# A change to a kernel

A Trainium2 kernel in Tile. Each change is traced through the code before it is run; then its result is given, and at the end why.

## The reference

~~~python
import numpy as np
import jax
import jax.numpy as jnp
def _softmax(x, axis=-1):
    return jax.nn.softmax(x, axis=axis)
def _gelu(x):
    return jax.nn.gelu(x, approximate=True)
def _silu(x):
    return jax.nn.silu(x)
def _sigmoid(x):
    return jax.nn.sigmoid(x)
def _layernorm(x, axis=-1, eps=1e-05):
    m = jnp.mean(x, axis=axis, keepdims=True)
    v = jnp.var(x, axis=axis, keepdims=True)
    return (x - m) / jnp.sqrt(v + eps)
def _scatter_add(tgt, idx, src, axis=0):
    return tgt.at[idx].add(src)
def _segment_sum(src, seg, n):
    return jax.ops.segment_sum(src, seg, n)
kernel_name = 'mk_adaln_ffn_d1_seqx_r2_a35757'
def setup_inputs(seed: int=0):
    np.random.seed(seed)
    _w = jnp.asarray
    def _rec_inputs():
        import jax
        import jax.numpy as jnp
        _rk = jax.random.key(seed)
        x = 0.5 + 0.2887 * jax.random.normal(jax.random.fold_in(_rk, 1), (8, 1024, 512), jnp.float32)
        _lenS = 1024 - jax.random.randint(jax.random.fold_in(_rk, 7), (8,), 0, max(1, 1024 // 4) + 1, jnp.int32)
        _lenS2 = 1024 - jax.random.randint(jax.random.fold_in(_rk, 8), (8,), 0, max(1, 1024 // 4) + 1, jnp.int32)
        condB_zX = jax.random.uniform(jax.random.fold_in(_rk, 11), (8,), jnp.float32, 0.0, 0.983423)
        condB_zY = jax.random.uniform(jax.random.fold_in(_rk, 12), (8,), jnp.float32, 0.0, 0.979075)
        condB_zR = jax.random.uniform(jax.random.fold_in(_rk, 13), (8,), jnp.float32, 0.0, 0.9968)
        return (x, condB_zX, condB_zY, condB_zR)
    x, condB_zX, condB_zY, condB_zR = _rec_inputs()
    def _L0_cond_setup():
        import jax, jax.numpy as jnp
        import numpy as np
        key = jax.random.key(seed)
        k1, k2, k3, k4 = jax.random.split(key, 4)
        B, H, W = (64, 512, 512)
        return {'y': jax.random.uniform(k1, (B, H, W), dtype=jnp.float32), 'zX': jax.random.uniform(k2, (B, 1), dtype=jnp.float32), 'zY': jax.random.uniform(k3, (B, 1), dtype=jnp.float32), 'zR': jax.random.uniform(k4, (B, 1), dtype=jnp.float32), 'dx': 1, 'dy': 1}
    _L0_cond_all = _L0_cond_setup()
    _L0_cond_in = {k: v for k, v in _L0_cond_all.items() if k in ()}
    del _L0_cond_all
    def _L0_ffn_setup():
        import jax, jax.numpy as jnp
        import numpy as np
        LORA_DIM = 16
        LORA_TOKEN_INDEX = 1
        B, S, D, H = (4, 1024, 512, 2048)
        key = jax.random.key(seed)
        ks = jax.random.split(key, 6)
        x = jax.random.normal(ks[0], (B, S, D), dtype=jnp.float32)
        W1 = jax.random.normal(ks[1], (H, D), dtype=jnp.float32) * 0.02
        b1 = jnp.zeros((H,), dtype=jnp.float32)
        W2 = jax.random.normal(ks[2], (D, H), dtype=jnp.float32) * 0.02
        b2 = jnp.zeros((D,), dtype=jnp.float32)
        scale = jnp.asarray(0.001, dtype=jnp.float32)
        return {'x': x, 'W1': W1, 'b1': b1, 'W2': W2, 'b2': b2, 'scale': scale}
    _L0_ffn_all = _L0_ffn_setup()
    _L0_ffn_in = {k: v for k, v in _L0_ffn_all.items() if k in ('W1', 'b1', 'W2', 'b2', 'scale')}
    del _L0_ffn_all
    return {'x': x, 'condB_zX': condB_zX, 'condB_zY': condB_zY, 'condB_zR': condB_zR, 'L0_ffn_W1': _L0_ffn_in['W1'], 'L0_ffn_b1': _L0_ffn_in['b1'], 'L0_ffn_W2': _L0_ffn_in['W2'], 'L0_ffn_b2': _L0_ffn_in['b2'], 'L0_ffn_scale': _L0_ffn_in['scale']}
def reference(x, condB_zX, condB_zY, condB_zR, L0_ffn_W1, L0_ffn_b1, L0_ffn_W2, L0_ffn_b2, L0_ffn_scale):
    import jax
    import jax.numpy as jnp
    def _L0_cond_ref(y, zX, zY, zR, dx, dy):
        import jax, jax.numpy as jnp
        import numpy as np
        yp_x = jnp.pad(y, ((0, 0), (0, 0), (1, 1)), mode='reflect')
        lap_x = (yp_x[:, :, :-2] - 2.0 * y + yp_x[:, :, 2:]) / (dx * dx)
        yp_y = jnp.pad(y, ((0, 0), (1, 1), (0, 0)), mode='reflect')
        lap_y = (yp_y[:, :-2, :] - 2.0 * y + yp_y[:, 2:, :]) / (dy * dy)
        du_dt = zX[:, :, None] * lap_x + zY[:, :, None] * lap_y + zR[:, :, None] * y * (1.0 - y)
        return du_dt
    def _L0_ffn_ref(x, W1, b1, W2, b2, scale):
        import jax, jax.numpy as jnp
        import numpy as np
        LORA_DIM = 16
        LORA_TOKEN_INDEX = 1
        B, S, D, H = (4, 1024, 512, 2048)
        Bx, Sx, Dx = x.shape
        Hx = W1.shape[0]
        lt = jax.lax.dynamic_slice_in_dim(x, LORA_TOKEN_INDEX, LORA_DIM, axis=1)
        even = lt[:, ::2, :]
        odd = lt[:, 1::2, :]
        m1 = (even[:, :4, :, None] * odd[:, :4, None, :]).reshape(Bx, Hx, Dx)
        m2 = (even[:, 4:, :, None] * odd[:, 4:, None, :]).reshape(Bx, Dx, Hx)
        h = jnp.einsum('bsd,hd->bsh', x, W1) + scale * jnp.einsum('bsd,bhd->bsh', x, m1) + b1
        h = jax.nn.gelu(h, approximate=False)
        out = jnp.einsum('bsh,oh->bso', h, W2) + scale * jnp.einsum('bsh,boh->bso', h, m2) + b2
        return out
    x = x + _L0_ffn_ref(_L0_cond_ref(x, condB_zX[:, None], condB_zY[:, None], condB_zR[:, None], 1, 1), L0_ffn_W1, L0_ffn_b1, L0_ffn_W2, L0_ffn_b2, L0_ffn_scale)
    return x
_drawn_inputs = setup_inputs
def setup_inputs(seed=0):
    import zlib
    import numpy as np
    out = dict(_drawn_inputs(seed))
    spreads = {'L0_ffn_b1': (0.0, 0.1), 'L0_ffn_b2': (0.0, 0.1)}
    factors = {'condB_zR': 3.461}
    for name, (base, spread) in spreads.items():
        noise = np.random.default_rng([zlib.crc32(name.encode()), seed]).standard_normal(out[name].shape)
        drawn = base * np.exp(spread * noise) if base else spread * noise
        out[name] = jnp.asarray(drawn.astype(out[name].dtype))
    for name, factor in factors.items():
        out[name] = (out[name] * factor).astype(out[name].dtype)
    return out
~~~

## The kernel

This version passes the check below.

~~~python
from contextlib import ExitStack
import concourse.bass as bass
import concourse.tile as tile
from concourse import mybir
from concourse._compat import with_exitstack
F32 = mybir.dt.float32
F32R = mybir.dt.float32r
AF = mybir.ActivationFunctionType
ALU = mybir.AluOpType
@with_exitstack
def kernel_body(
    ctx: ExitStack,
    tc: tile.TileContext,
    x: bass.AP,
    zx: bass.AP,
    zy: bass.AP,
    zr: bass.AP,
    w1: bass.AP,
    b1: bass.AP,
    w2: bass.AP,
    b2: bass.AP,
    scale: bass.AP,
    out: bass.AP,
):
    nc = tc.nc
    P = 128
    NB, S, D = x.shape
    H = w1.shape[0]
    NQ = H // D
    NT = 8 * NQ
    LA = 2
    const = ctx.enter_context(tc.tile_pool(name="const", bufs=1))
    xin = ctx.enter_context(tc.tile_pool(name="xin", bufs=1))
    tmp = ctx.enter_context(tc.tile_pool(name="tmp", bufs=6))
    stg = ctx.enter_context(tc.tile_pool(name="stg", bufs=5))
    ytp = ctx.enter_context(tc.tile_pool(name="ytp", bufs=2))
    ring = ctx.enter_context(tc.tile_pool(name="ring", bufs=4))
    gp = ctx.enter_context(tc.tile_pool(name="gp", bufs=3))
    ep = ctx.enter_context(tc.tile_pool(name="ep", bufs=2))
    accp = ctx.enter_context(tc.tile_pool(name="accp", bufs=2))
    ps_h = ctx.enter_context(tc.tile_pool(name="ps_h", bufs=4, space=bass.MemoryType.PSUM))
    ps_o = ctx.enter_context(tc.tile_pool(name="ps_o", bufs=1, space=bass.MemoryType.PSUM))
    w1b = const.tile([P, 4, NQ, 4, P], F32, name="w1b")
    w2b = const.tile([P, NQ, 4, D], F32, name="w2b")
    b2bc = const.tile([P, D], F32, name="b2bc")
    b1t = const.tile([P, 32], F32, name="b1t")
    zxs = const.tile([P, NB], F32, name="zxs")
    zys = const.tile([P, NB], F32, name="zys")
    zrs = const.tile([P, NB], F32, name="zrs")
    nzr = const.tile([P, NB], F32, name="nzr")
    k0s = const.tile([P, NB], F32, name="k0s")
    scl = const.tile([P, 1], F32, name="scl")
    xt = x.tensor
    ot = out.tensor
    def bcast(ap, n):
        return bass.AP(ap.tensor, 0, [[0, P], [1, n]])
    xtiles = {}
    def load_x(b, blk):
        X = xin.tile([P, 18, 130], F32, name="X")
        xtiles[b, blk] = X
        for g in range(4):
            c0 = 1 if g == 0 else 0
            c1 = 129 if g == 3 else 130
            col = 128 * g - 1 + c0
            lo, hi = 32 * g, 32 * g + 32
            row = S * b + 512 * blk - 1
            def src(r, npart, nrow, s0=0):
                off = (row + 16 * s0 + r) * D + col
                return bass.AP(xt, off, [[16 * D, npart], [D, nrow], [1, c1 - c0]])
            if b == 0 and blk == 0:
                nc.sync.dma_start(X[lo:hi, 1:18, c0:c1], src(1, 32, 17))
                nc.sync.dma_start(X[lo + 1 : hi, 0:1, c0:c1], src(0, 31, 1, 1))
            elif b == NB - 1 and blk == 1:
                nc.sync.dma_start(X[lo:hi, 0:17, c0:c1], src(0, 32, 17))
                nc.sync.dma_start(X[lo : hi - 1, 17:18, c0:c1], src(17, 31, 1))
            else:
                nc.sync.dma_start(X[lo:hi, :, c0:c1], src(0, 32, 18))
            if blk == 0:
                nc.gpsimd.tensor_copy(X[lo : lo + 1, 0, c0:c1], X[lo : lo + 1, 2, c0:c1])
            else:
                nc.sync.dma_start(
                    X[hi - 1 : hi, 17:18, c0:c1],
                    bass.AP(xt, (S * b + S - 2) * D + col, [[D, 1], [D, 1], [1, c1 - c0]]),
                )
        nc.gpsimd.tensor_copy(X[0:32, :, 0:1], X[0:32, :, 2:3])
        nc.gpsimd.tensor_copy(X[96:128, :, 129:130], X[96:128, :, 127:128])
    acc = {}
    def load_acc(b, blk):
        A = accp.tile([P, 4, D], F32, name="A")
        acc[b, blk] = A
        for jl in range(4):
            nc.sync.dma_start(
                A[32 * jl : 32 * jl + 32, :, :],
                bass.AP(xt, (S * b + 512 * blk + jl) * D, [[16 * D, 32], [4 * D, 4], [1, D]]),
            )
        for n in range(4):
            nc.gpsimd.tensor_tensor(A[:, n, :], A[:, n, :], b2bc, ALU.add)
    def store_acc(b, blk):
        A = acc.pop((b, blk))
        for jl in range(4):
            nc.sync.dma_start(
                bass.AP(ot, (S * b + 512 * blk + jl) * D, [[16 * D, 32], [4 * D, 4], [1, D]]),
                A[32 * jl : 32 * jl + 32, :, :],
            )
    def prep_w(q):
        A = accp.tile([P, 16, P], F32, name="A")
        B = accp.tile([P, 16, P], F32, name="A")
        for g in range(4):
            gs_ = slice(32 * g, 32 * g + 32)
            nc.sync.dma_start(
                A[gs_], bass.AP(w1.tensor, q * D * D + P * g, [[D, 32], [32 * D, 16], [1, P]])
            )
        for g in range(4):
            gs_ = slice(32 * g, 32 * g + 32)
            nc.sync.dma_start(
                B[gs_], bass.AP(w2.tensor, q * D + P * g, [[H, 32], [32 * H, 16], [1, P]])
            )
        for k in range(4):
            nc.vector.transpose(
                w1b[:, :, q, :, 32 * k : 32 * k + 32].rearrange("p d h c -> p h d c"),
                A[:, 4 * k : 4 * k + 4, :].rearrange("p h (d c) -> p h d c", d=4),
            )
        for k in range(4):
            nc.vector.transpose(
                w2b[:, q, :, P * k : P * k + P].rearrange("p f (k s) -> p k f s", k=4),
                B[:, 4 * k : 4 * k + 4, :].rearrange("p k (f c) -> p k f c", f=4),
            )
    stash = {}
    osc = {}
    stage = {}
    def chunk(b, blk, n):
        X = xtiles[b, blk]
        r = 4 * n + 1
        xc = X[:, r : r + 4, 1:129]
        ta = tmp.tile([P, 4, P], F32, name="t")
        tb = tmp.tile([P, 4, P], F32, name="t")
        tcc = tmp.tile([P, 4, P], F32, name="t")
        y = tmp.tile([P, 4, P], F32, name="t")
        nc.scalar.activation(
            tcc, xc, AF.Identity, bias=k0s[:, b : b + 1], scale=nzr[:, b : b + 1]
        )
        nc.vector.tensor_tensor(ta, X[:, r : r + 4, 0:128], X[:, r : r + 4, 2:130], ALU.add)
        nc.vector.tensor_tensor(
            tb, X[:, r - 1 : r + 3, 1:129], X[:, r + 1 : r + 5, 1:129], ALU.add
        )
        nc.vector.tensor_tensor(tcc, tcc, xc, ALU.mult)
        nc.vector.scalar_tensor_tensor(ta, ta, zxs[:, b : b + 1], tcc, ALU.mult, ALU.add)
        nc.vector.scalar_tensor_tensor(y, tb, zys[:, b : b + 1], ta, ALU.mult, ALU.add)
        st = stg.tile([P, 4, P], F32, name="st")
        stage[b, blk, n] = st
        nc.vector.transpose(
            st.rearrange("p f (j s) -> p j f s", j=4), y.rearrange("p j (f c) -> p j f c", f=4)
        )
        if blk == 0:
            if n == 0:
                stash[b] = ep.tile([P, 8, P], F32, name="stash")
                osc[b] = ep.tile([P, 4, 8], F32, name="osc")
            nc.scalar.activation(
                stash[b][:, 2 * n : 2 * n + 2, :], y[:, 1:4:2, :], AF.Copy, scale=scl[:, 0:1]
            )
            o = osc[b]
            if n == 0:
                nc.scalar.copy(o[:, :, 0:1], st[:, :, 64:65])
                nc.scalar.copy(o[:, :, 7:8], st[:, :, 1:2])
            else:
                nc.scalar.copy(o[:, :, 2 * n - 1 : 2 * n + 1], st[:, :, 0:65:64])
    yt = {}
    def split_y(b, blk, n):
        if n == 0:
            yt[b, blk] = (
                ytp.tile([P, 4, 512], F32R, name="yhi"),
                ytp.tile([P, 4, 512], F32R, name="ylo"),
            )
        yh, yl = yt[b, blk]
        st = stage.pop((b, blk, n))
        cs = slice(128 * n, 128 * n + 128)
        nc.scalar.copy(yh[:, :, cs], st)
        nc.vector.tensor_tensor(yl[:, :, cs], st, yh[:, :, cs].bitcast(F32), ALU.subtract)
    evs = {}
    def bcast_e(b, q):
        e1 = ep.tile([P, 4, P], F32, name="e1")
        e2 = ep.tile([P, 4, P], F32, name="e2")
        evs[b, q] = (e1, e2)
        sv = stash[b]
        for g in range(4):
            cs = slice(32 * g, 32 * g + 32)
            nc.gpsimd.partition_broadcast(
                e1[:, :, cs], sv[32 * g : 32 * g + 1, q, :].rearrange("p (f c) -> p f c", f=4)
            )
            nc.gpsimd.partition_broadcast(e2[:, :, cs], sv[32 * g : 32 * g + 1, 4:8, q::4])
    w1e = {}
    w2e = {}
    def split_w(name, eff):
        hi = ring.tile([P, 4, P], F32R, name=name + "h")
        lo = ring.tile([P, 4, P], F32R, name=name + "l")
        nc.scalar.copy(hi, eff)
        nc.vector.tensor_tensor(lo, eff, hi.bitcast(F32), ALU.subtract)
        return hi, lo
    def fold1(b, q, f):
        e1 = evs[b, q][0]
        o = osc[b]
        eff = tmp.tile([P, 4, P], F32, name="t")
        for fd in range(4):
            nc.vector.scalar_tensor_tensor(
                eff[:, fd, :], e1[:, f, :], o[:, fd, q : q + 1], w1b[:, fd, q, f, :],
                ALU.mult, ALU.add,
            )
        w1e[b, q, f] = split_w("w1", eff)
    def fold2(b, q, f):
        e2 = evs[b, q][1]
        o = osc[b]
        eff = tmp.tile([P, 4, P], F32, name="t")
        for t in range(4):
            nc.vector.scalar_tensor_tensor(
                eff[:, t, :], e2[:, t, :], o[:, f, 4 + t : 5 + t], w2b[:, q, f, P * t : P * t + P],
                ALU.mult, ALU.add,
            )
        w2e[b, q, f] = split_w("w2", eff)
    gs = {}
    def where(i):
        b, s = divmod(i, NT)
        return b, s // 8, (s // 4) % 2, s % 4
    def mm1(i):
        b, q, blk, f = where(i)
        wh, wl = w1e[b, q, f]
        yh, yl = yt[b, blk]
        h = ps_h.tile([P, 512], F32, name="h")
        for fd in range(4):
            for k, (w, y) in enumerate(((wh, yh), (wh, yl), (wl, yh))):
                nc.tensor.matmul(
                    h, w[:, fd, :], y[:, fd, :], start=fd == 0 and k == 0, stop=fd == 3 and k == 2
                )
        g = tmp.tile([P, 512], F32, name="t")
        gh = gp.tile([P, 512], F32R, name="gh")
        gl = gp.tile([P, 512], F32R, name="gl")
        nc.scalar.activation(g, h, AF.Gelu, bias=b1t[:, 4 * q + f : 4 * q + f + 1])
        nc.scalar.copy(gh, g)
        nc.vector.tensor_tensor(gl, g, gh.bitcast(F32), ALU.subtract)
        gs[i] = (gh, gl)
    pso = {}
    def mm2(i):
        b, q, blk, f = where(i)
        wh, wl = (w.rearrange("p t o -> p (t o)") for w in w2e[b, q, f])
        gh, gl = gs.pop(i)
        for n in range(4):
            if f == 0:
                pso[n] = ps_o.tile([P, D], F32, name=f"o{n}")
            cs = slice(128 * n, 128 * n + 128)
            for k, (g, w) in enumerate(((gh, wh), (gh, wl), (gl, wh))):
                nc.tensor.matmul(
                    pso[n], g[:, cs], w, start=f == 0 and k == 0, stop=f == 3 and k == 2
                )
        if f == 3:
            A = acc[b, blk]
            for n in range(4):
                nc.vector.tensor_tensor(A[:, n, :], pso[n], A[:, n, :], ALU.add)
            if q == NQ - 1:
                store_acc(b, blk)
    ev = {}
    def at(step, fn, *a):
        ev.setdefault(step, []).append((fn, a))
    first = -40
    for b in range(NB):
        B = NT * b
        if b == 0:
            for n in range(4):
                at(-26 + n, chunk, 0, 0, n)
            for n in range(4):
                at(-10, split_y, 0, 0, n)
            at(-12, bcast_e, 0, 0)
            for f in range(4):
                at(-8 + f, fold1, 0, 0, f)
                at(-8 + f, fold2, 0, 0, f)
        else:
            at(B - 28, load_x, b, 0)
            for n, s in enumerate((22, 21, 14, 13)):
                at(B - s, chunk, b, 0, n)
            for n in range(4):
                at(B - 5, split_y, b, 0, n)
        at(B - 12, load_x, b, 1)
        for n, s in enumerate((6, 5, 4, 3)):
            at(B - s, chunk, b, 1, n)
            at(B - (2, 2, 1, 0)[n], split_y, b, 1, n)
        for q in range(NQ):
            Q = B + 8 * q
            if Q == 0:
                continue
            at(Q - 6, bcast_e, b, q)
            for f in range(4):
                at(Q - 4 + f, fold1, b, q, f)
                at(Q - 2 + f, fold2, b, q, f)
        for blk in range(2):
            at(B + 4 * blk, load_acc, b, blk)
    for q in range(1, NQ):
        at(q - 4, prep_w, q)
    for dst, src in ((zxs, zx), (zys, zy), (zrs, zr)):
        nc.scalar.dma_start(dst, bcast(src, NB))
    nc.scalar.dma_start(scl, bcast(scale, 1))
    load_x(0, 0)
    nc.vector.tensor_scalar(nzr, zrs, -1.0, None, ALU.mult)
    nc.vector.scalar_tensor_tensor(k0s, zxs, -2.0, zrs, ALU.mult, ALU.add)
    nc.vector.scalar_tensor_tensor(k0s, zys, -2.0, k0s, ALU.mult, ALU.add)
    prep_w(0)
    b1r = const.tile([P, 32], F32, name="b1r")
    nc.gpsimd.memset(b1r, 0.0)
    for g in range(4):
        for q in range(NQ):
            lo = 32 * g + 4 * q
            nc.gpsimd.dma_start(
                b1r[lo : lo + 4, :],
                bass.AP(b1.tensor, D * q + P * g, [[32, 4], [1, 32]]),
            )
    nc.vector.transpose(b1t, b1r)
    nc.scalar.dma_start(b2bc, bcast(b2, D))
    N = NB * NT
    for i in range(first, N):
        if 0 <= i + LA < N:
            mm1(i + LA)
        if i >= 0:
            mm2(i)
        for fn, a in ev.get(i, ()):
            fn(*a)
_INS = [
    "x", "condB_zX", "condB_zY", "condB_zR",
    "L0_ffn_W1", "L0_ffn_b1", "L0_ffn_W2", "L0_ffn_b2", "L0_ffn_scale",
]
_OUTS = [((8, 1024, 512), "float32")]
def kernel(**inputs):
    import numpy as _np
    import concourse.bacc as _bacc
    import concourse.tile as _tile
    from concourse import mybir as _mybir
    from concourse.bass_utils import run_bass_kernel_spmd as _run
    nc = _bacc.Bacc("TRN2", target_bir_lowering=False, num_devices=1)
    arrays, args = {}, []
    for name in _INS:
        a = _np.ascontiguousarray(inputs[name])
        if a.ndim == 0:
            a = a.reshape(1)
        arrays[f"in_{name}_dram"] = a
        args.append(nc.dram_tensor(f"in_{name}_dram", a.shape, _mybir.dt.from_np(a.dtype), kind="ExternalInput").ap())
    for i, (shape, dtype) in enumerate(_OUTS):
        dt = _mybir.dt.from_np(_np.dtype(dtype))
        args.append(nc.dram_tensor(f"out_{i}_dram", shape, dt, kind="ExternalOutput").ap())
    with _tile.TileContext(nc) as tc:
        kernel_body(tc, *args)
    r = _run(nc, [arrays], core_ids=[0])
    got = tuple(r.results[0][f"out_{i}_dram"] for i in range(len(_OUTS)))
    return got[0]
~~~

## The check

Each version is built for the chip and then run in the instruction-level simulator with its race detector on. The run must end, and the outputs must be finite and agree with the reference within bounds. A version can fail by a data race, a semaphore race, a deadlock, NaN or inf, wrong values, a read of memory that it has not written, or a refusal by the build. The simulator fills memory that was never written with NaN and refuses most reads of bytes that still belong to an earlier tile. Tile gives a tile its slot at its first write; tiles of one tag take their slots in the order in which the code first writes them, while other ready work may be reordered; a deadlock over slots is found when the kernel is built. The race detector takes semaphore waits and drains, with what follows from them, as order. Queue order serves between TensorE's matmuls and transposes, except in the row-tile case below; on another engine it does not order a compute instruction's write after an earlier compute instruction's read, whatever the distance. It also counts as data races, when nothing orders them, two engines on one PSUM bank and 32-partition quadrant, reads included; two matmuls from different row tiles of one tiling mode into one bank and quadrant; and two Pool instructions in which different Q7 cores both read or both write the same 16 partitions, the cores being counted from each operand's start partition. A wait on an engine's compute instruction covers its earlier compute instructions. Most reads of SBUF or PSUM bytes last written under another tensor's name are refused, padding included.

## Change 1, to the kernel above

~~~diff
--- before.py
+++ after.py
@@ -3,6 +3,7 @@
 import concourse.tile as tile
 from concourse import mybir
 from concourse._compat import with_exitstack
+from concourse.masks import make_identity
 F32 = mybir.dt.float32
 F32R = mybir.dt.float32r
 AF = mybir.ActivationFunctionType
@@ -28,22 +29,39 @@
     H = w1.shape[0]
     NQ = H // D
     NT = 8 * NQ
-    LA = 2
+    LA = 3
+    ACTF = {1:1,2:1}
+    F1 = LA + 2
+    F2 = 3
+    FA = 2,3
+    FB = 2,3
+    X1 = (-1,0,1,2)
+    WE = 0
+    W1 = -1
+    W2 = 0
+    R23 = (0, 1)
+    CW = 4
+    EB = 7
+    CH0 = (18, 16, 14, 12)
+    CH1 = (9, 7, 5, 3)
+    SP0 = (5, 5, 5, 5)
+    SP1 = (2, 2, 1, 0)
     const = ctx.enter_context(tc.tile_pool(name="const", bufs=1))
     xin = ctx.enter_context(tc.tile_pool(name="xin", bufs=1))
-    tmp = ctx.enter_context(tc.tile_pool(name="tmp", bufs=6))
+    tmp = ctx.enter_context(tc.tile_pool(name="tmp", bufs=4))
     stg = ctx.enter_context(tc.tile_pool(name="stg", bufs=5))
     ytp = ctx.enter_context(tc.tile_pool(name="ytp", bufs=2))
     ring = ctx.enter_context(tc.tile_pool(name="ring", bufs=4))
-    gp = ctx.enter_context(tc.tile_pool(name="gp", bufs=3))
+    gp = ctx.enter_context(tc.tile_pool(name="gp", bufs=4))
     ep = ctx.enter_context(tc.tile_pool(name="ep", bufs=2))
     accp = ctx.enter_context(tc.tile_pool(name="accp", bufs=2))
     ps_h = ctx.enter_context(tc.tile_pool(name="ps_h", bufs=4, space=bass.MemoryType.PSUM))
     ps_o = ctx.enter_context(tc.tile_pool(name="ps_o", bufs=1, space=bass.MemoryType.PSUM))
-    w1b = const.tile([P, 4, NQ, 4, P], F32, name="w1b")
+    w1b = const.tile([P, NQ, 4, D], F32, name="w1b")
     w2b = const.tile([P, NQ, 4, D], F32, name="w2b")
+    ident = const.tile([P, P], F32, name="ident")
     b2bc = const.tile([P, D], F32, name="b2bc")
-    b1t = const.tile([P, 32], F32, name="b1t")
+    b1t = const.tile([P, NQ, 4], F32, name="b1t")
     zxs = const.tile([P, NB], F32, name="zxs")
     zys = const.tile([P, NB], F32, name="zys")
     zrs = const.tile([P, NB], F32, name="zrs")
@@ -55,35 +73,43 @@
     def bcast(ap, n):
         return bass.AP(ap.tensor, 0, [[0, P], [1, n]])
     xtiles = {}
-    def load_x(b, blk):
-        X = xin.tile([P, 18, 130], F32, name="X")
+    def load_x(b, blk, X=None, cuts=(0, 18), eng=nc.gpsimd):
+        if X is None:
+            X = xin.tile([P, 18, 130], F32, name="X")
         xtiles[b, blk] = X
-        for g in range(4):
-            c0 = 1 if g == 0 else 0
-            c1 = 129 if g == 3 else 130
-            col = 128 * g - 1 + c0
-            lo, hi = 32 * g, 32 * g + 32
-            row = S * b + 512 * blk - 1
-            def src(r, npart, nrow, s0=0):
-                off = (row + 16 * s0 + r) * D + col
-                return bass.AP(xt, off, [[16 * D, npart], [D, nrow], [1, c1 - c0]])
-            if b == 0 and blk == 0:
-                nc.sync.dma_start(X[lo:hi, 1:18, c0:c1], src(1, 32, 17))
-                nc.sync.dma_start(X[lo + 1 : hi, 0:1, c0:c1], src(0, 31, 1, 1))
-            elif b == NB - 1 and blk == 1:
-                nc.sync.dma_start(X[lo:hi, 0:17, c0:c1], src(0, 32, 17))
-                nc.sync.dma_start(X[lo : hi - 1, 17:18, c0:c1], src(17, 31, 1))
-            else:
-                nc.sync.dma_start(X[lo:hi, :, c0:c1], src(0, 32, 18))
-            if blk == 0:
-                nc.gpsimd.tensor_copy(X[lo : lo + 1, 0, c0:c1], X[lo : lo + 1, 2, c0:c1])
-            else:
-                nc.sync.dma_start(
-                    X[hi - 1 : hi, 17:18, c0:c1],
-                    bass.AP(xt, (S * b + S - 2) * D + col, [[D, 1], [D, 1], [1, c1 - c0]]),
-                )
-        nc.gpsimd.tensor_copy(X[0:32, :, 0:1], X[0:32, :, 2:3])
-        nc.gpsimd.tensor_copy(X[96:128, :, 129:130], X[96:128, :, 127:128])
+        row = S * b + 512 * blk - 1
+        cols = [(1, 130), (0, 130), (0, 130), (0, 129)]
+        def dma(g, s0, s1, r0, r1, at=None):
+            c0, c1 = cols[g]
+            if at is None:
+                at = row + 16 * s0 + r0
+            nc.sync.dma_start(
+                X[32 * g + s0 : 32 * g + s1, r0:r1, c0:c1],
+                bass.AP(
+                    xt, at * D + 128 * g - 1 + c0,
+                    [[16 * D, s1 - s0], [D, r1 - r0], [1, c1 - c0]],
+                ),
+            )
+        move = nc.scalar.copy if eng is nc.scalar else eng.tensor_copy
+        for r0, r1 in zip(cuts[:-1], cuts[1:]):
+            first = b == 0 and blk == 0 and r0 == 0
+            final = b == NB - 1 and blk == 1 and r1 == 18
+            for g in range(4):
+                dma(g, 0, 32, r0 + first, r1 - final)
+            rs = slice(max(r0, 1), min(r1, 17))
+            move(X[0:32, rs, 0:1], X[0:32, rs, 2:3])
+            move(X[96:128, rs, 129:130], X[96:128, rs, 127:128])
+            for g in range(4):
+                if first:
+                    dma(g, 1, 32, 0, 1)
+                if final:
+                    dma(g, 0, 31, 17, 18)
+                if blk == 0 and r0 == 0:
+                    lo = 32 * g
+                    c0, c1 = cols[g]
+                    move(X[lo : lo + 1, 0, c0:c1], X[lo : lo + 1, 2, c0:c1])
+                if blk == 1 and r1 == 18:
+                    dma(g, 31, 32, 17, 18, S * b + S - 2)
     acc = {}
     def load_acc(b, blk):
         A = accp.tile([P, 4, D], F32, name="A")
@@ -95,65 +121,88 @@
             )
         for n in range(4):
             nc.gpsimd.tensor_tensor(A[:, n, :], A[:, n, :], b2bc, ALU.add)
-    def store_acc(b, blk):
-        A = acc.pop((b, blk))
+    def store_acc(b, blk, n0=0, n1=4):
+        A = acc[b, blk]
         for jl in range(4):
             nc.sync.dma_start(
-                bass.AP(ot, (S * b + 512 * blk + jl) * D, [[16 * D, 32], [4 * D, 4], [1, D]]),
-                A[32 * jl : 32 * jl + 32, :, :],
-            )
-    def prep_w(q):
-        A = accp.tile([P, 16, P], F32, name="A")
-        B = accp.tile([P, 16, P], F32, name="A")
-        for g in range(4):
-            gs_ = slice(32 * g, 32 * g + 32)
-            nc.sync.dma_start(
-                A[gs_], bass.AP(w1.tensor, q * D * D + P * g, [[D, 32], [32 * D, 16], [1, P]])
-            )
-        for g in range(4):
-            gs_ = slice(32 * g, 32 * g + 32)
-            nc.sync.dma_start(
-                B[gs_], bass.AP(w2.tensor, q * D + P * g, [[H, 32], [32 * H, 16], [1, P]])
-            )
-        for k in range(4):
-            nc.vector.transpose(
-                w1b[:, :, q, :, 32 * k : 32 * k + 32].rearrange("p d h c -> p h d c"),
-                A[:, 4 * k : 4 * k + 4, :].rearrange("p h (d c) -> p h d c", d=4),
-            )
-        for k in range(4):
-            nc.vector.transpose(
-                w2b[:, q, :, P * k : P * k + P].rearrange("p f (k s) -> p k f s", k=4),
-                B[:, 4 * k : 4 * k + 4, :].rearrange("p k (f c) -> p k f c", f=4),
-            )
+                bass.AP(
+                    ot, (S * b + 512 * blk + 4 * n0 + jl) * D,
+                    [[16 * D, 32], [4 * D, n1 - n0], [1, D]],
+                ),
+                A[32 * jl : 32 * jl + 32, n0:n1, :],
+            )
+    w2n = {}
+    def load_w1(q):
+        nc.sync.dma_start(
+            w1b[:, q, :, :], bass.AP(w1.tensor, q * D * D, [[4 * D, P], [D, 4], [1, D]])
+        )
+    def load_w2(q):
+        w2n[q] = min(q + 1, NQ - 1)
+        nc.sync.dma_start(
+            w2b[:, w2n[q], :, :], bass.AP(w2.tensor, q * D, [[H, P], [P * H, 4], [1, D]])
+        )
+    def turn(pt, srcs):
+        for k, a in enumerate(srcs):
+            nc.tensor.transpose(pt[:, P * k : P * k + P], a, ident)
+    def bank(f, early):
+        if early:
+            return ps_o.tile([P, D], F32, name=f"o{f}")
+        return ps_h.tile([P, 512], F32, name="h")
+    turned = {}
+    def prep_w1(q, f, early=False):
+        turn_w1(q, f, early)
+        copy_w1(q, f)
+    def turn_w1(q, f, early=False):
+        pt = turned[q, f] = bank(f, early)
+        turn(pt, [w1b[:, q, f, k::4] for k in range(4)])
+    def copy_w1(q, f):
+        nc.scalar.copy(w1b[:, q, f, :], turned.pop((q, f)))
+    def prep_w2(q, fs, early=False):
+        pts = [bank(f, early) for f in fs]
+        for f, pt in zip(fs, pts):
+            turn(pt, [w2b[:, w2n[q], k, f::4] for k in range(4)])
+        for f, pt in zip(fs, pts):
+            nc.scalar.copy(w2b[:, q, f, :], pt)
     stash = {}
     osc = {}
     stage = {}
+    parts = {}
     def chunk(b, blk, n):
+        react(b, blk, n)
+        stencil(b, blk, n)
+        keep(b, blk, n)
+    def react(b, blk, n):
+        st = stg.tile([P, 4, P], F32, name="st")
+        stage[b, blk, n] = st
+        r = 4 * n + 1
+        nc.scalar.activation(
+            st, xtiles[b, blk][:, r : r + 4, 1:129], AF.Identity,
+            bias=k0s[:, b : b + 1], scale=nzr[:, b : b + 1],
+        )
+    def stencil(b, blk, n, mid=None):
         X = xtiles[b, blk]
         r = 4 * n + 1
-        xc = X[:, r : r + 4, 1:129]
         ta = tmp.tile([P, 4, P], F32, name="t")
-        tb = tmp.tile([P, 4, P], F32, name="t")
-        tcc = tmp.tile([P, 4, P], F32, name="t")
         y = tmp.tile([P, 4, P], F32, name="t")
-        nc.scalar.activation(
-            tcc, xc, AF.Identity, bias=k0s[:, b : b + 1], scale=nzr[:, b : b + 1]
-        )
         nc.vector.tensor_tensor(ta, X[:, r : r + 4, 0:128], X[:, r : r + 4, 2:130], ALU.add)
         nc.vector.tensor_tensor(
-            tb, X[:, r - 1 : r + 3, 1:129], X[:, r + 1 : r + 5, 1:129], ALU.add
+            y, X[:, r - 1 : r + 3, 1:129], X[:, r + 1 : r + 5, 1:129], ALU.add
         )
-        nc.vector.tensor_tensor(tcc, tcc, xc, ALU.mult)
-        nc.vector.scalar_tensor_tensor(ta, ta, zxs[:, b : b + 1], tcc, ALU.mult, ALU.add)
-        nc.vector.scalar_tensor_tensor(y, tb, zys[:, b : b + 1], ta, ALU.mult, ALU.add)
-        st = stg.tile([P, 4, P], F32, name="st")
-        stage[b, blk, n] = st
+        if mid:
+            mid()
+        st = stage[b, blk, n]
+        nc.vector.tensor_tensor(st, st, X[:, r : r + 4, 1:129], ALU.mult)
+        nc.vector.scalar_tensor_tensor(ta, ta, zxs[:, b : b + 1], st, ALU.mult, ALU.add)
+        nc.vector.scalar_tensor_tensor(y, y, zys[:, b : b + 1], ta, ALU.mult, ALU.add)
+        parts[b, blk, n] = y, st
         nc.vector.transpose(
-            st.rearrange("p f (j s) -> p j f s", j=4), y.rearrange("p j (f c) -> p j f c", f=4)
+            st.rearrange("p f (j s) -> p j f s", j=4), y.rearrange("p j (c f) -> p j f c", f=4)
         )
+    def keep(b, blk, n):
+        y, st = parts.pop((b, blk, n))
         if blk == 0:
-            if n == 0:
-                stash[b] = ep.tile([P, 8, P], F32, name="stash")
+            if b not in stash:
+                stash[b] = const.tile([P, 8, P], F32, name="stash")
                 osc[b] = ep.tile([P, 4, 8], F32, name="osc")
             nc.scalar.activation(
                 stash[b][:, 2 * n : 2 * n + 2, :], y[:, 1:4:2, :], AF.Copy, scale=scl[:, 0:1]
@@ -166,7 +215,7 @@
                 nc.scalar.copy(o[:, :, 2 * n - 1 : 2 * n + 1], st[:, :, 0:65:64])
     yt = {}
     def split_y(b, blk, n):
-        if n == 0:
+        if (b, blk) not in yt:
             yt[b, blk] = (
                 ytp.tile([P, 4, 512], F32R, name="yhi"),
                 ytp.tile([P, 4, 512], F32R, name="ylo"),
@@ -176,73 +225,96 @@
         cs = slice(128 * n, 128 * n + 128)
         nc.scalar.copy(yh[:, :, cs], st)
         nc.vector.tensor_tensor(yl[:, :, cs], st, yh[:, :, cs].bitcast(F32), ALU.subtract)
-    evs = {}
-    def bcast_e(b, q):
-        e1 = ep.tile([P, 4, P], F32, name="e1")
-        e2 = ep.tile([P, 4, P], F32, name="e2")
-        evs[b, q] = (e1, e2)
-        sv = stash[b]
+    e1s = {}
+    e2s = {}
+    def bcast_e1(b, q):
+        assert b + 1 not in stash
+        e1 = e1s[b, q] = ep.tile([P, 4, P], F32, name="e1")
         for g in range(4):
             cs = slice(32 * g, 32 * g + 32)
             nc.gpsimd.partition_broadcast(
-                e1[:, :, cs], sv[32 * g : 32 * g + 1, q, :].rearrange("p (f c) -> p f c", f=4)
-            )
-            nc.gpsimd.partition_broadcast(e2[:, :, cs], sv[32 * g : 32 * g + 1, 4:8, q::4])
+                e1[:, :, cs],
+                stash[b][32 * g : 32 * g + 1, q, :].rearrange("p (c f) -> p f c", f=4),
+            )
+    def bcast_e2(b, q):
+        assert b + 1 not in stash
+        e2 = e2s[b, q] = ep.tile([P, 4, P], F32, name="e2")
+        for g in range(4):
+            cs = slice(32 * g, 32 * g + 32)
+            nc.gpsimd.partition_broadcast(
+                e2[:, :, cs], stash[b][32 * g : 32 * g + 1, 4:8, q::4]
+            )
     w1e = {}
     w2e = {}
-    def split_w(name, eff):
+    def fold(name, e, o, base, on_act):
         hi = ring.tile([P, 4, P], F32R, name=name + "h")
         lo = ring.tile([P, 4, P], F32R, name=name + "l")
+        eff = tmp.tile([P, 4, P], F32, name="t")
+        base = base.rearrange("p (k h) -> p k h", k=4)
+        for k in range(4):
+            if on_act:
+                nc.scalar.activation(eff[:, k, :], e[k], AF.Copy, scale=o[k])
+            else:
+                nc.vector.scalar_tensor_tensor(
+                    eff[:, k, :], e[k], o[k], base[:, k, :], ALU.mult, ALU.add
+                )
+        if on_act:
+            nc.vector.tensor_tensor(eff, eff, base, ALU.add)
         nc.scalar.copy(hi, eff)
         nc.vector.tensor_tensor(lo, eff, hi.bitcast(F32), ALU.subtract)
         return hi, lo
-    def fold1(b, q, f):
-        e1 = evs[b, q][0]
-        o = osc[b]
-        eff = tmp.tile([P, 4, P], F32, name="t")
-        for fd in range(4):
-            nc.vector.scalar_tensor_tensor(
-                eff[:, fd, :], e1[:, f, :], o[:, fd, q : q + 1], w1b[:, fd, q, f, :],
-                ALU.mult, ALU.add,
-            )
-        w1e[b, q, f] = split_w("w1", eff)
-    def fold2(b, q, f):
-        e2 = evs[b, q][1]
-        o = osc[b]
-        eff = tmp.tile([P, 4, P], F32, name="t")
-        for t in range(4):
-            nc.vector.scalar_tensor_tensor(
-                eff[:, t, :], e2[:, t, :], o[:, f, 4 + t : 5 + t], w2b[:, q, f, P * t : P * t + P],
-                ALU.mult, ALU.add,
-            )
-        w2e[b, q, f] = split_w("w2", eff)
+    def fold1(b, q, f, on_act=False):
+        e = e1s[b, q][:, f, :]
+        o = [osc[b][:, k, q : q + 1] for k in range(4)]
+        w1e[b, q, f] = fold("w1", [e] * 4, o, w1b[:, q, f, :], on_act)
+    def fold2(b, q, f, on_act=False):
+        e = [e2s[b, q][:, k, :] for k in range(4)]
+        o = [osc[b][:, f, 4 + k : 5 + k] for k in range(4)]
+        w2e[b, q, f] = fold("w2", e, o, w2b[:, q, f, :], on_act)
+    plain = [(q, blk) for q in range(NQ) for blk in range(2)]
+    opening = [(0, 0), (1, 0), (1, 1), (0, 1)] + plain[4:]
+    steps = []
+    for b in range(NB):
+        groups = opening if b == 0 else plain
+        for k, (q, blk) in enumerate(groups):
+            steps += [(b, q, blk, f, k) for f in range(4)]
+    N = len(steps)
     gs = {}
-    def where(i):
-        b, s = divmod(i, NT)
-        return b, s // 8, (s // 4) % 2, s % 4
-    def mm1(i):
-        b, q, blk, f = where(i)
+    hs = {}
+    def mm1(i, c0=0, c1=512):
+        b, q, blk, f = steps[i][:4]
         wh, wl = w1e[b, q, f]
         yh, yl = yt[b, blk]
-        h = ps_h.tile([P, 512], F32, name="h")
+        if c0 == 0:
+            hs[i] = ps_h.tile([P, 512], F32, name="h")
+            gs[i] = (
+                gp.tile([P, 512], F32R, name="gh"),
+                gp.tile([P, 512], F32R, name="gl"),
+            )
+        h = hs[i]
+        gh, gl = gs[i]
+        cs = slice(c0, c1)
         for fd in range(4):
             for k, (w, y) in enumerate(((wh, yh), (wh, yl), (wl, yh))):
                 nc.tensor.matmul(
-                    h, w[:, fd, :], y[:, fd, :], start=fd == 0 and k == 0, stop=fd == 3 and k == 2
+                    h[:, cs], w[:, fd, :], y[:, fd, cs],
+                    start=fd == 0 and k == 0, stop=fd == 3 and k == 2,
                 )
-        g = tmp.tile([P, 512], F32, name="t")
-        gh = gp.tile([P, 512], F32R, name="gh")
-        gl = gp.tile([P, 512], F32R, name="gl")
-        nc.scalar.activation(g, h, AF.Gelu, bias=b1t[:, 4 * q + f : 4 * q + f + 1])
-        nc.scalar.copy(gh, g)
-        nc.vector.tensor_tensor(gl, g, gh.bitcast(F32), ALU.subtract)
-        gs[i] = (gh, gl)
+    def act1(i, c0=0, c1=512):
+        b, q, blk, f = steps[i][:4]
+        h = hs[i]
+        gh, gl = gs[i]
+        cs = slice(c0, c1)
+        g = tmp.tile([P, 512], F32, name="t")[:, cs]
+        nc.scalar.activation(g, h[:, cs], AF.Gelu, bias=b1t[:, q, f : f + 1])
+        nc.scalar.copy(gh[:, cs], g)
+        nc.vector.tensor_tensor(gl[:, cs], g, gh[:, cs].bitcast(F32), ALU.subtract)
     pso = {}
-    def mm2(i):
-        b, q, blk, f = where(i)
+    def mm2(i, ns=range(4)):
+        b, q, blk, f, pos = steps[i]
         wh, wl = (w.rearrange("p t o -> p (t o)") for w in w2e[b, q, f])
-        gh, gl = gs.pop(i)
-        for n in range(4):
+        gh, gl = gs[i]
+        for n in ns:
             if f == 0:
                 pso[n] = ps_o.tile([P, D], F32, name=f"o{n}")
             cs = slice(128 * n, 128 * n + 128)
@@ -252,74 +324,136 @@
                 )
         if f == 3:
             A = acc[b, blk]
-            for n in range(4):
+            for n in ns:
                 nc.vector.tensor_tensor(A[:, n, :], pso[n], A[:, n, :], ALU.add)
-            if q == NQ - 1:
+            if pos >= 2 * NQ - 2 and len(ns) == 4:
                 store_acc(b, blk)
     ev = {}
     def at(step, fn, *a):
         ev.setdefault(step, []).append((fn, a))
-    first = -40
+    for f in range(4):
+        if f >= WE:
+            at(W1 + f, prep_w1, 1, f)
+        at(W2 + f, prep_w2, 1, (f,))
+    for n in range(4):
+        at(X1[n], chunk, 0, 1, n)
+        at(X1[n], split_y, 0, 1, n)
+    at(6, load_acc, 0, 1)
+    at(8, load_w1, 2)
+    at(8, load_w2, 2)
+    at(9, load_w1, 3)
+    at(13, load_w2, 3)
+    for f in range(4):
+        at(10 + f, prep_w1, 2, f)
+        at(10 + f, prep_w2, 2, (f,))
+        at(16 + f, prep_w1, 3, f)
+    at(18, prep_w2, 3, range(4))
     for b in range(NB):
         B = NT * b
-        if b == 0:
-            for n in range(4):
-                at(-26 + n, chunk, 0, 0, n)
-            for n in range(4):
-                at(-10, split_y, 0, 0, n)
-            at(-12, bcast_e, 0, 0)
-            for f in range(4):
-                at(-8 + f, fold1, 0, 0, f)
-                at(-8 + f, fold2, 0, 0, f)
-        else:
+        if b > 0:
             at(B - 28, load_x, b, 0)
-            for n, s in enumerate((22, 21, 14, 13)):
+            for n, s in enumerate(CH0):
                 at(B - s, chunk, b, 0, n)
-            for n in range(4):
-                at(B - 5, split_y, b, 0, n)
-        at(B - 12, load_x, b, 1)
-        for n, s in enumerate((6, 5, 4, 3)):
-            at(B - s, chunk, b, 1, n)
-            at(B - (2, 2, 1, 0)[n], split_y, b, 1, n)
-        for q in range(NQ):
-            Q = B + 8 * q
+            for n, s in enumerate(SP0):
+                at(B - s, split_y, b, 0, n)
+            at(B - 12, load_x, b, 1)
+            for n, s in enumerate(CH1):
+                at(B - s, chunk, b, 1, n)
+            for n, s in enumerate(SP1):
+                at(B - s, split_y, b, 1, n)
+            for blk in range(2):
+                at(B + 4 * blk, load_acc, b, blk)
+        groups = opening if b == 0 else plain
+        starts = [
+            (B + 4 * k, q) for k, (q, blk) in enumerate(groups)
+            if k == 0 or groups[k - 1][0] != q
+        ]
+        for n, (Q, q) in enumerate(starts):
             if Q == 0:
                 continue
-            at(Q - 6, bcast_e, b, q)
+            if n > 1:
+                at(starts[n - 2][0] + 1, bcast_e1, b, q)
+                at(starts[n - 2][0] + 1, bcast_e2, b, q)
+            elif b > 0:
+                at(B - EB, bcast_e1, b, q)
+                at(B - EB, bcast_e2, b, q)
             for f in range(4):
-                at(Q - 4 + f, fold1, b, q, f)
-                at(Q - 2 + f, fold2, b, q, f)
-        for blk in range(2):
-            at(B + 4 * blk, load_acc, b, blk)
-    for q in range(1, NQ):
-        at(q - 4, prep_w, q)
-    for dst, src in ((zxs, zx), (zys, zy), (zrs, zr)):
-        nc.scalar.dma_start(dst, bcast(src, NB))
-    nc.scalar.dma_start(scl, bcast(scale, 1))
-    load_x(0, 0)
+                at(Q - F1 + f, fold1, b, q, f, ACTF[1])
+                at(Q - F2 + f, fold2, b, q, f, ACTF[2])
+    warm = const.tile([P, 1], F32, name="warm")
+    nc.vector.memset(warm, 0.0)
+    nc.scalar.activation(warm, warm, AF.Gelu)
+    nc.scalar.dma_start(zys, bcast(zy, NB))
+    nc.gpsimd.dma_start(zrs, bcast(zr, NB))
+    nc.gpsimd.dma_start(zxs, bcast(zx, NB))
+    load_x(0, 0, cuts=(0, 10, 18), eng=nc.vector)
+    nc.gpsimd.dma_start(scl, bcast(scale, 1))
+    make_identity(nc, ident)
+    load_w1(0)
+    nc.gpsimd.dma_start(b1t, bass.AP(b1.tensor, 0, [[4, P], [D, NQ], [1, 4]]))
+    nc.gpsimd.dma_start(b2bc, bcast(b2, D))
+    load_w2(0)
+    room = w1b[:, 2:4, :, :].rearrange("p q f d -> p (q f d)")[:, 0 : 18 * 130]
+    load_x(0, 1, X=room.rearrange("p (r c) -> p r c", c=130))
+    load_w1(1)
+    load_w2(1)
+    load_acc(0, 0)
     nc.vector.tensor_scalar(nzr, zrs, -1.0, None, ALU.mult)
     nc.vector.scalar_tensor_tensor(k0s, zxs, -2.0, zrs, ALU.mult, ALU.add)
     nc.vector.scalar_tensor_tensor(k0s, zys, -2.0, k0s, ALU.mult, ALU.add)
-    prep_w(0)
-    b1r = const.tile([P, 32], F32, name="b1r")
-    nc.gpsimd.memset(b1r, 0.0)
-    for g in range(4):
-        for q in range(NQ):
-            lo = 32 * g + 4 * q
-            nc.gpsimd.dma_start(
-                b1r[lo : lo + 4, :],
-                bass.AP(b1.tensor, D * q + P * g, [[32, 4], [1, 32]]),
-            )
-    nc.vector.transpose(b1t, b1r)
-    nc.scalar.dma_start(b2bc, bcast(b2, D))
-    N = NB * NT
-    for i in range(first, N):
-        if 0 <= i + LA < N:
-            mm1(i + LA)
-        if i >= 0:
+    for n in (1, 0):
+        react(0, 0, n)
+        stencil(0, 0, n)
+    keep(0, 0, 0)
+    bcast_e1(0, 0)
+    split_y(0, 0, 1)
+    split_y(0, 0, 0)
+    for f in range(4):
+        prep_w1(0, f, early=True)
+        fold1(0, 0, f, f in FA)
+        mm1(f, 0, 256)
+        if f == R23[0]:
+            react(0, 0, 2)
+        if f == R23[1]:
+            react(0, 0, 3)
+    keep(0, 0, 1)
+    for n in (2, 3):
+        stencil(0, 0, n)
+        keep(0, 0, n)
+    for f in range(4):
+        act1(f, 0, 256)
+    split_y(0, 0, 2)
+    split_y(0, 0, 3)
+    bcast_e2(0, 0)
+    prep_w2(0, range(4), early=True)
+    for f in range(4):
+        if f < WE:
+            turn_w1(1, f, early=True)
+    for f in range(4):
+        mm1(f, 256, 512)
+        fold2(0, 0, f, f in FB)
+        act1(f, 256, 512)
+        if f >= CW and f - CW < WE:
+            copy_w1(1, f - CW)
+    for f in range(max(0, min(4 - CW, WE)), WE):
+        copy_w1(1, f)
+    bcast_e1(0, 1)
+    bcast_e2(0, 1)
+    done = 4
+    for i in range(-1, N):
+        while done <= min(i + LA, N - 1):
+            mm1(done)
+            act1(done)
+            done += 1
+        if 0 <= i < N - 2:
             mm2(i)
         for fn, a in ev.get(i, ()):
             fn(*a)
+    for n in range(4):
+        for i in (N - 2, N - 1):
+            mm2(i, (n,))
+        if n % 2:
+            store_acc(NB - 1, 1, n - 1, n + 1)
 _INS = [
     "x", "condB_zX", "condB_zY", "condB_zR",
     "L0_ffn_W1", "L0_ffn_b1", "L0_ffn_W2", "L0_ffn_b2", "L0_ffn_scale",
~~~

### Trace

1. Hunks in order.
   - Constants and pools: `LA=3`, `tmp` 6→4, `gp` 3→4. `w1b` becomes [P,NQ,4,D], `ident` is added, `b1t` becomes [P,NQ,4].
   - `load_x`: optional `X`, `cuts`, and engine for the halo copies.
   - `store_acc`: row ranges. `prep_w` is replaced by `load_w1`/`load_w2` (raw weights, `w2n` slot map) and by PE transposes in `prep_w1`/`prep_w2` using the `o{f}` or `h` banks.
   - `chunk` is split into `react`/`stencil`/`keep`; `stash` moves to a one-slot pool; the feature order becomes (c f).
   - `bcast_e` is split in two; `fold` gets an ACT form; `steps` uses a new opening order; `mm1`/`act1` take column halves; `mm2` takes `ns`.
   - Event table, prologue and tail are rewritten.

2. SBUF bytes per partition.
   - w1b+w2b 65536, ident 512, b2bc 2048, stash 4096, X 9360, tmp 8192, stg 10240.
   - ytp 32768, ring 32768, gp 16384, ep 8448, accp 16384.
   - The sum is 206736 plus a few hundred for small tiles, against about 212992 usable. It fits. PSUM is 4 `h` plus 4 `o` banks = 8.

3. Does the new layout agree between W1 and y?
   - `load_w1` puts row h=512q+4p+f at [p,q,f,:]. The transpose of `k::4` gives [d', 128k+p] = W1[512q+4p+f, 4d'+k].
   - y with `(c f)` puts feature 128g+4c+f on partition 32g+c in group f, which is d=4d'+f. They match.
   - `b1t` uses 4p+f, and e1 with `(c f)` gives p=32g+c. For W2, transposing `f::4` of row block k gives [p, 128k+o'] = W2[128k+o', 512q+4p+f], matching e2 and `osc[:, f, 4+t]`. The layout closes.

4. Does `room` alias live data? It covers 2340 of the 4096 elements of w1b[:,2:4]. It is written under the name w1b, and `chunk(0,1,n)` reads it at steps -1 to 2. `load_w1(2)` is at 8 and `load_w1(3)` at 9, both later in the code. Corner elements at rows 0 and 17, columns 0 and 129, are never read: the side reads use rows 1..16 and the vertical reads use columns 1..128.

5. Half-bank matmuls: `mm1(f,0,256)` completes its group and then `mm1(f,256,512)` starts again in the same bank. The Trainium skill (PSUM) says `first_mm` clears bits over the bank, not data, and the first half gets no further accumulation. `act1(f,0,256)` reads it first, and the semaphores Tile generates serialize bank accesses of two engines. It closes.

6. Ring slots: q=1 has start 4, so fold1 is at -1..2 and mm1(4) at i=1 finds f=0. Fold1 for the second (0,0) is at 7..10, while mm1(8+f) was issued at i=5+f, before slot f is retaken. Fold2 is at Q-3+f and the last mm2 of the old slot is at Q-4+f. These close.

7. Broadcasts: for b=0, q=0 again at 1, q=2 at 5, q=3 at 13. The first `chunk(1,0,0)` is at 32-18=14, so the assertions hold and the one-slot stash is free. e1/e2 have two slots: at 5 the q=1 tile is replaced, and its last fold2 is at 4. At 13 the second q=0 tile is replaced, and its last fold2 is at 12.

8. Can `stg` with 5 slots deadlock? Blk 0 takes four st tiles (B-18..B-12), blk 1 n=0 the fifth at B-9, and n=1 a sixth at B-7, before `split_y(b,0,n)` at B-5 frees any.
   - The sixth waits for split_y(b,0,0). That needs only its own st and the yhi/ylo slots of (b-1,0), whose last mm1 is issued at i=B-8.
   - It needs no `t` tile and nothing from the stuck chunk. Chunk (b,1,1) may hold two of four `t` slots, leaving two for others. Ready work can pass it, so no cycle appears.

9. `xin` has one slot: `load_x(b,1)` at B-12 is registered after `chunk(b,0,3)` at B-12, so the chunk reads first. Registration order within a step is the order of tracing, since `ev` is appended by `at` and run by `for fn, a in ev.get(i, ())`.

10. Raw W2 slots: `w2n[q] = min(q + 1, NQ - 1)`.
    - load_w2(0) → slot 1, and prep_w2(0) writes slot 0 from it.
    - load_w2(1) → slot 2. prep_w2(1,(f,)) at 0..3 reads slot 2 and writes slot 1, piece f.
    - load_w2(2) at 8 → slot 3. prep_w2(2,(f,)) at 10, 11, 12, 13 reads slot 3 and writes slot 2.
    - load_w2(3) → min(4,3) = slot 3, by `at(13, load_w2, 3)`.

11. Is step 13 ordered safely? `at(13, load_w2, 3)` stands above the loop holding `at(10 + f, prep_w2, 2, (f,))`. So ev[13] begins load_w2(3), prep_w1(2,3), prep_w2(2,(3,)). The load overwrites all of `w2b[:, 3, :, :]` with W2 columns 1536..2047 before `turn(pt, [w2b[:, w2n[q], k, f::4] ...])` for q=2, f=3 is traced.
    - Tile tracks this as an ordinary read after write and makes the transpose wait for the DMA. There is no race, and the values are finite and initialised. Pieces f=0..2 were traced before the load and are right.
    - `w2b[:, 2, 3, :]` therefore holds W2[:, 1536+4p+3] instead of W2[:, 1024+4p+3].

12. Does the wrong piece reach the output? fold2(0,2,3) is at 16-3+3=16, reads `w2b[:, 2, 3, :]`, and every later batch does too. Nothing rewrites slot 2. One sixteenth of the hidden units (128 of 2048) is multiplied by the wrong columns.
    - With y of order 1, h is about 0.45 and gelu about 0.25, so the FFN output is about 0.2. Swapping 128 independent columns errs by roughly 0.25·0.02·sqrt(128)·1.4 ≈ 0.08 on outputs near 0.6. This is far above rounding.

13. prep_w2(3,range(4)) at 18 transposes all four pieces into `h` banks before the copies into slot 3, so its in-place use is right. Its fold2 is at 21 and later. W1 is in place per f and has no such overlap. Tail: mm2 for N-2 and N-1 per n adds f=2 then f=3, and stores rows in pairs; it is sound.

14. Forecast: the certain fault is the load of q=3's W2 into slot 3 ahead of the last q=2 transpose. It holds on every schedule because the dependence is recorded in code order. The `stg` wait is the only possible earlier failure, and it closes. The run should end with finite but wrong values.

Verdict before the run: it gives wrong values (chance of passing: 4 in 100).

### Result

The version gave wrong values.

~~~text
output 0 (8, 1024, 512): relative error 1.193e-01 (under 2e-2 is asked for); farthest at (2, 6, 374): 0.018898427486419678 for 0.5635190010070801
~~~

## Trying a fix

Steps 11 and 12 found this. The relative error 1.193e-01, over the 2e-2 asked for, fits the q=2, f=3 piece turned from q=3's columns. Every batch folds that piece, so the farthest point can be (2, 6, 374), where 0.0189 stands for 0.5635.

~~~diff
--- before.py
+++ after.py
@@ -343,5 +343,5 @@
     at(8, load_w2, 2)
     at(9, load_w1, 3)
-    at(13, load_w2, 3)
+    at(14, load_w2, 3)
     for f in range(4):
         at(10 + f, prep_w1, 2, f)
~~~

At step 14 the load follows all four q=2 transposes, the last at 13, and precedes prep_w2(3, range(4)) at 18 and its first fold2 at 21. Folds for q=2 read slot 2, so slot 3 is free; Tile makes the DMA wait for the transposes. No tile, slot or byte is added. The remaining risk is a second wrong value that the first one hid; the layouts and the other weight slots, recounted, show none. Chance of passing: 95 in 100.

The patched version passed the check.

The pass confirms that the step of `load_w2(3)` was the whole of what the check saw; the patched version was not run on a chip. The patch cures the fault and adds no order beyond the need. It gives up one step of the load's lead, 4 steps before `prep_w2` at 18 where there were 5. Placing `at(13, load_w2, 3)` below the loop that registers `prep_w2, 2, (f,)` would also serve.

## Why change 1 failed

The deciding rule comes from the code's trace order: Tile keeps a read after a write as written, so it guards the bytes and not which block the reader meant. Before the change `prep_w` staged raw W2 in a fresh tile `B` for each q, and a reload could not take the place of data still to be read. A chip would compute the same wrong product, since the program itself encodes it (not run).

The trace in hindsight. The forecast was right, and by the real cause. Steps 10 and 11 decided it: the shared slot 3 and the order inside step 13. Step 12 carried the wrong piece to the output; its rough sizes for y and h were guesses, but 0.08 on 0.6 is about 0.13, close to the reported error. The SBUF total recounts to 206736 bytes, the broadcasts fall at 1, 5 and 13, and the fold steps agree. The pass of the patched version settles step 8's open doubt over the sixth `st` tile as far as the build goes, and in the simulator supports the layout in step 3, the `room` alias in step 4 and the half-bank groups in step 5.

To carry over. When bytes of one tile are loaded again with other data, here through the clamped index `min(q + 1, NQ - 1)`, list the events of the reload's step in registration order and check that every reader of the old contents is traced before the reload.
